# Reordered start-up: whole-piece loads per queue, interleaved first matmuls, deferred output stores and a later start for the second weight group

A Trainium2 kernel in raw Bass, reviewed for correctness before it was run.

## The reference

~~~python
import numpy as np
import jax
import jax.numpy as jnp
def _softmax(x, axis=-1):
    return jax.nn.softmax(x, axis=axis)
def _gelu(x):
    return jax.nn.gelu(x, approximate=True)
def _silu(x):
    return jax.nn.silu(x)
def _sigmoid(x):
    return jax.nn.sigmoid(x)
def _layernorm(x, axis=-1, eps=1e-05):
    m = jnp.mean(x, axis=axis, keepdims=True)
    v = jnp.var(x, axis=axis, keepdims=True)
    return (x - m) / jnp.sqrt(v + eps)
def _scatter_add(tgt, idx, src, axis=0):
    return tgt.at[idx].add(src)
def _segment_sum(src, seg, n):
    return jax.ops.segment_sum(src, seg, n)
kernel_name = 'mk_cond_resid_d2_seqx_r2_6278c0'
def setup_inputs(seed: int=0):
    np.random.seed(seed)
    _w = jnp.asarray
    def _rec_inputs():
        import jax
        import jax.numpy as jnp
        _rk = jax.random.key(seed)
        x = -7.109e-05 + 0.9999 * jax.random.normal(jax.random.fold_in(_rk, 1), (32, 128, 2048), jnp.float32)
        _lenS = 128 - jax.random.randint(jax.random.fold_in(_rk, 7), (32,), 0, max(1, 128 // 4) + 1, jnp.int32)
        _lenS2 = 128 - jax.random.randint(jax.random.fold_in(_rk, 8), (32,), 0, max(1, 128 // 4) + 1, jnp.int32)
        itok_B_0_15 = jax.random.randint(jax.random.fold_in(_rk, 11), (32,), 0, 16, jnp.int32)
        itok_B_3_7 = jax.random.randint(jax.random.fold_in(_rk, 12), (32,), 3, 8, jnp.int32)
        return (x, itok_B_0_15, itok_B_3_7)
    x, itok_B_0_15, itok_B_3_7 = _rec_inputs()
    def _L0_cond_setup():
        import jax, jax.numpy as jnp
        import numpy as np
        B, C, T = (64, 128, 2048)
        S, D = (16, 128)
        key = jax.random.key(seed)
        k1, k2, k3 = jax.random.split(key, 3)
        x = jax.random.normal(k1, (B, C, T), dtype=jnp.float32)
        condition = jax.random.randint(k2, (B,), 0, S, dtype=jnp.int64)
        bound = float(np.sqrt(6.0 / C))
        weights = jax.random.uniform(k3, (S, C, D), dtype=jnp.float32, minval=-bound, maxval=bound)
        return {'x': x, 'condition': condition, 'weights': weights}
    _L0_cond_all = _L0_cond_setup()
    _L0_cond_in = {k: v for k, v in _L0_cond_all.items() if k in ('weights',)}
    del _L0_cond_all
    def _L1_cond_setup():
        import jax, jax.numpy as jnp
        import numpy as np
        MAX_LORAS, OUT, IN = (8, 2048, 2048)
        B, S = (4, 1024)
        key = jax.random.key(seed)
        k1, k2, k3 = jax.random.split(key, 3)
        x = jax.random.normal(k1, (B, S, IN), dtype=jnp.float32)
        weight = jax.random.normal(k2, (MAX_LORAS, OUT, IN), dtype=jnp.float32) * 0.02
        adapter_ids = jax.random.randint(k3, (B,), 0, MAX_LORAS, dtype=jnp.int32)
        return {'x': x, 'weight': weight, 'adapter_ids': adapter_ids}
    _L1_cond_all = _L1_cond_setup()
    _L1_cond_in = {k: v for k, v in _L1_cond_all.items() if k in ('weight',)}
    del _L1_cond_all
    return {'x': x, 'itok_B_0_15': itok_B_0_15, 'itok_B_3_7': itok_B_3_7, 'L0_cond_weights': _L0_cond_in['weights'], 'L1_cond_weight': _L1_cond_in['weight']}
def reference(x, itok_B_0_15, itok_B_3_7, L0_cond_weights, L1_cond_weight):
    import jax
    import jax.numpy as jnp
    def _L0_cond_ref(x, condition, weights):
        import jax, jax.numpy as jnp
        import numpy as np
        B, C, T = (64, 128, 2048)
        S, D = (16, 128)
        W = weights[condition]
        return jnp.einsum('bct,bcd->bdt', x, W)
    def _L1_cond_ref(x, weight, adapter_ids):
        import jax, jax.numpy as jnp
        import numpy as np
        MAX_LORAS, OUT, IN = (8, 2048, 2048)
        B, S = (4, 1024)
        w = weight[adapter_ids]
        return jnp.einsum('bsi,boi->bso', x, w)
    x = x + _L0_cond_ref(x, itok_B_0_15, L0_cond_weights)
    x = x + _L1_cond_ref(x, L1_cond_weight, itok_B_3_7)
    return x
_drawn_inputs = setup_inputs
def setup_inputs(seed=0):
    import zlib
    import numpy as np
    out = dict(_drawn_inputs(seed))
    spreads = {}
    factors = {}
    for name, (base, spread) in spreads.items():
        noise = np.random.default_rng([zlib.crc32(name.encode()), seed]).standard_normal(out[name].shape)
        drawn = base * np.exp(spread * noise) if base else spread * noise
        out[name] = jnp.asarray(drawn.astype(out[name].dtype))
    for name, factor in factors.items():
        out[name] = (out[name] * factor).astype(out[name].dtype)
    return out
~~~

## The kernel before

This version passed the check below.

~~~python
from contextlib import ExitStack
import concourse.bass as bass
from concourse import mybir
F32 = mybir.dt.float32
F32R = mybir.dt.float32r
I32 = mybir.dt.int32
ALU = mybir.AluOpType
COPY = mybir.ActivationFunctionType.Copy
AX_X = mybir.AxisListType.X
ds = bass.ds
P = 128
B = 32
T = 2048
NC = 512
CHUNKS = T // NC
STEPS = CHUNKS * B
KB = T // P
SQ = 32
QUAD = P // SQ
PIECES = 4
KP = KB // PIECES
PF = SQ * KP
XF = T // QUAD
OA = NC // SQ
WBUF = KB * NC
HALF = KP * NC // 2
RAMP = 4
AHEAD = 2
UP, DOWN = (0, 1), (2, 3)
XQ = T // PIECES
EXPERTS = 8
MAXQ = 32
DMA = 16
def build(nc, x, cond, adapter, w0, w1, out):
    ctx = ExitStack()
    with ctx:
        def sb(name, shape, dt=F32):
            return ctx.enter_context(nc.sbuf_tensor(name, shape, dt))
        def ps(name, shape):
            return ctx.enter_context(nc.psum_tensor(name, shape, F32))
        def sem(name):
            return ctx.enter_context(nc.semaphore(name))
        w_high = sb("w_high", [P, 2 * WBUF], F32R)
        w_low = sb("w_low", [P, 2 * WBUF], F32R)
        w_nat = [sb(f"w_nat{s}", [P, OA * PF]) for s in range(2)]
        w_turn = [sb(f"w_turn{s}", [P, KP * NC]) for s in range(2)]
        x_nat = sb("x_nat", [P, QUAD * XF])
        x_turn = sb("x_turn", [P, KB * P])
        x_high = [sb(f"x_high{s}", [P, KB * P], F32R) for s in range(2)]
        x_low = [sb(f"x_low{s}", [P, KB * P], F32R) for s in range(2)]
        z_raw = sb("z_raw", [P, NC])
        z_high = sb("z_high", [P, NC], F32R)
        z_low = sb("z_low", [P, NC], F32R)
        a_full = [sb(f"a_full{s}", [P, P]) for s in range(2)]
        a_high = sb("a_high", [P, P], F32R)
        a_low = sb("a_low", [P, P], F32R)
        out_sb = [sb(f"out_sb{s}", [P, NC]) for s in range(2)]
        ident = sb("ident", [P, P])
        chunk_seq, counting, key_row, not_before, at_step, own, before, before_group, hot = (
            x_turn[:, i * P:(i + 1) * P] for i in range(9))
        by_group = hot[:, 0:2 * MAXQ]
        grid = x_turn[:, 9 * P:9 * P + EXPERTS * B].rearrange("p (e b) -> p e b", b=B)
        has = x_turn[:, 11 * P:11 * P + EXPERTS * B].rearrange("p (e b) -> p e b", b=B)
        small = x_turn[:, 13 * P:15 * P]
        counts, score, expert_no = (small[:, i * EXPERTS:(i + 1) * EXPERTS] for i in range(3))
        from_last, other, place, in_first, order = (small[:, 32 + i * B:32 + (i + 1) * B] for i in range(5))
        lead = small[0:1, 32 + 5 * B:32 + 5 * B + 8]
        part_i = sb("part_i", [P, 1], I32)
        seq_i = sb("seq_i", [P, 1], I32)
        quad_i = sb("quad_i", [P, 1], I32)
        ids_row = sb("ids_row", [P, B], I32)
        cond_i = sb("cond_i", [P, 1], I32)
        expert_i = sb("expert_i", [P, 1], I32)
        best_i = sb("best_i", [P, 1], I32)
        first_e = sb("first_e", [P, 1], I32)
        cols = sb("cols", [P, 16])
        COLS = ["seq", "cond", "result", "group", "first_row", "first_eye", "one",
                "quad", "key", "group_key", "rank", "start", "first", "row", "next_group", "expert"]
        def col(first, last=None):
            return cols[:, COLS.index(first):COLS.index(last or first) + 1]
        SEQ, COND, RESULT, GROUP = range(4)
        step_tab = sb("step_tab", [4, STEPS + 2], I32)
        buffer_tab = sb("buffer_tab", [4, STEPS + 2], I32)
        ROW, EYE, FIRST = range(3)
        group_tab = sb("group_tab", [3, 2 * MAXQ + 2], I32)
        first_row_tab = sb("first_row_tab", [1, 1], I32)
        first_seq_tab = sb("first_seq_tab", [1, 8], I32)
        z_ps = [ps(f"z_ps{s}", [P, NC]) for s in range(RAMP)]
        out_ps = ps("out_ps", [P, NC])
        group_ps, group_tab_ps, step_ps = z_ps[1][:, 0:1], z_ps[1][0:3, P:P + 2 * MAXQ], z_ps[0][0:4, 0:STEPS]
        ids_loaded = sem("ids_loaded")
        own_loaded = sem("own_loaded")
        consts_made = sem("consts_made")
        sort_step = sem("sort_step")
        sort_mm = sem("sort_mm")
        first_known = sem("first_known")
        tables_made = sem("tables_made")
        w_loaded = [sem(f"w_loaded{s}") for s in range(2)]
        w_diag = sem("w_diag")
        w_half_turned = sem("w_half_turned")
        w_turned = sem("w_turned")
        w_rounded = sem("w_rounded")
        w_ready = sem("w_ready")
        xq_loaded = [sem(f"xq_loaded{s}") for s in range(RAMP)]
        xq_turned = sem("xq_turned")
        xq_high_made = sem("xq_high_made")
        xq_split = sem("xq_split")
        x_loaded = sem("x_loaded")
        x_turned = sem("x_turned")
        x_high_made = sem("x_high_made")
        x_split = sem("x_split")
        a_loaded = [sem(f"a_loaded{s}") for s in range(2)]
        a_ready = sem("a_ready")
        a_high_made = sem("a_high_made")
        a_split = sem("a_split")
        gemm_done = sem("gemm_done")
        z_copied = sem("z_copied")
        z_split = sem("z_split")
        out_made = sem("out_made")
        out_copied = sem("out_copied")
        out_stored = [sem(f"out_stored{s}") for s in range(2)]
        ramp_high = [x_high[0][:], x_high[1][:]] + [w_high[:, WBUF + s * T:WBUF + (s + 1) * T] for s in (2, 3)]
        ramp_low = [x_low[0][:], x_low[1][:]] + [w_low[:, WBUF + s * T:WBUF + (s + 1) * T] for s in (2, 3)]
        block = ctx.enter_context(nc.Block())
        def by_step(eng, row, t, most, tab=step_tab):
            return eng.value_load(tab[row:row + 1, ds(t, 1)], min_val=0, max_val=most)
        def of_group(eng, row, q, most, least=0):
            return eng.value_load(group_tab[row:row + 1, ds(q, 1)], min_val=least, max_val=most)
        def count_groups(eng):
            return by_step(eng, GROUP, STEPS - 1, MAXQ - 1) + 1
        def load_sequence(eng, b):
            for j in range(QUAD):
                eng.dma_start(x_nat[j * SQ:(j + 1) * SQ, :].rearrange("p (a f) -> p a f", a=QUAD),
                              x[ds(b, 1), :, j * XF:(j + 1) * XF].rearrange("o (a p) f -> p (o a) f", p=SQ))\
                    .then_inc(x_loaded, DMA)
        rows = w1.rearrange("e o i -> (e o) i")
        def first_row(eng):
            return eng.value_load(first_row_tab[:], min_val=0, max_val=rows.shape[0] - NC)
        def first_seq(eng, s):
            return eng.value_load(first_seq_tab[:, s:s + 1], min_val=0, max_val=B - 1)
        def load_piece(eng, m, row, quads):
            chunk = rows[ds(row, NC), :].rearrange("(a p) i -> p a i", p=SQ)
            for j in quads:
                i0 = j * XF + m * PF
                eng.dma_start(w_nat[m % 2][j * SQ:(j + 1) * SQ, :].rearrange("p (a f) -> p a f", f=PF),
                              chunk[:, :, i0:i0 + PF]).then_inc(w_loaded[m % 2], DMA)
        def load_x_quarter(eng, m, s, b, quads):
            for j in quads:
                i0 = j * XF + m * PF
                eng.dma_start(x_nat[j * SQ:(j + 1) * SQ, s * XQ:(s + 1) * XQ].rearrange("p (a f) -> p a f", a=QUAD),
                              x[ds(b, 1), :, i0:i0 + PF].rearrange("o (a p) f -> p (o a) f", p=SQ))\
                    .then_inc(xq_loaded[s], DMA)
        @block.sync
        def _(sp):
            sp.dma_start(ids_row[:], adapter.partition_broadcast(P)).then_inc(ids_loaded, DMA)
            sp.dma_start(cond_i[:], bass.AP(cond.tensor, 0, [[0, CHUNKS], [1, B], [1, 1]])).then_inc(own_loaded, DMA)
            sp.dma_start(expert_i[:], bass.AP(adapter.tensor, 0, [[0, CHUNKS], [1, B], [1, 1]])).then_inc(own_loaded, DMA)
            sp.wait_ge(first_known, 1)
            row0 = first_row(sp)
            load_piece(sp, 0, row0, UP)
            sp.wait_ge(first_known, 2)
            seqs = {}
            for s in (0, 2):
                seqs[s] = first_seq(sp, s)
                load_x_quarter(sp, 0, s, seqs[s], UP + DOWN)
            for m in range(1, PIECES):
                sp.wait_ge(w_turned, m + 1)
                load_piece(sp, m, row0, UP + DOWN)
                for s in (0, 2):
                    sp.wait_ge(xq_turned, (m - 1) * RAMP + s + 1)
                    load_x_quarter(sp, m, s, seqs[s], UP + DOWN)
            sp.wait_ge(tables_made, 2)
            row1 = of_group(sp, ROW, 1, rows.shape[0] - NC)
            for i in range(AHEAD):
                b = by_step(sp, SEQ, RAMP + i, B - 1)
                for m in range(PIECES):
                    if i == 0:
                        sp.wait_ge(xq_turned, (PIECES - 1) * RAMP + m + 1)
                    else:
                        sp.wait_ge(x_turned, 2 * (RAMP + i - 1) + m // 2 + 1)
                    load_x_quarter(sp, m, m, b, UP + DOWN)
                sp.wait_ge(w_turned, PIECES + i + 1)
                load_piece(sp, i, row1, UP + DOWN)
            for m in range(AHEAD, PIECES):
                sp.wait_ge(w_turned, PIECES + m + 1)
                load_piece(sp, m, row1, UP + DOWN)
            with sp.Fori(2, count_groups(sp)) as q:
                row = of_group(sp, ROW, q, rows.shape[0] - NC)
                for m in range(PIECES):
                    sp.wait_ge(w_turned, q * PIECES + m + 1)
                    load_piece(sp, m, row, UP + DOWN)
        @block.gpsimd
        def _(pool):
            pool.sem_inc(x_split, 2 * RAMP)
            nc.gpsimd.iota(grid, [[1, EXPERTS], [0, B]], channel_multiplier=0,
                           allow_small_or_imprecise_dtypes=True).then_inc(consts_made, 1)
            nc.gpsimd.iota(expert_no, [[1, EXPERTS]], channel_multiplier=0,
                           allow_small_or_imprecise_dtypes=True).then_inc(consts_made, 1)
            nc.gpsimd.iota(from_last, [[-1, B]], base=B, channel_multiplier=0,
                           allow_small_or_imprecise_dtypes=True).then_inc(consts_made, 1)
            nc.gpsimd.memset(ident[:], 0.0).then_inc(consts_made, 1)
            nc.gpsimd.iota(chunk_seq.rearrange("p (c b) -> p c b", b=B), [[512, CHUNKS], [1, B]], channel_multiplier=0,
                           allow_small_or_imprecise_dtypes=True).then_inc(consts_made, 1)
            nc.gpsimd.iota(counting, [[1, P]], channel_multiplier=0,
                           allow_small_or_imprecise_dtypes=True).then_inc(consts_made, 1)
            nc.gpsimd.iota(part_i[:], [[0, 1]], channel_multiplier=1).then_inc(consts_made, 1)
            pool.wait_ge(consts_made, 4)
            nc.gpsimd.affine_select(out=ident[:], in_=ident[:], compare_op=ALU.not_equal, fill=1.0, base=0,
                                    pattern=[[-1, P]], channel_multiplier=1).then_inc(consts_made, 1)
            pool.wait_ge(consts_made, CONSTS)
            def x_rest(t, s, halves=(0, 1)):
                for h in halves:
                    half = slice(h * T // 2, (h + 1) * T // 2)
                    pool.wait_ge(x_high_made, t * 2 + (h + 1))
                    nc.gpsimd.tensor_tensor(x_low[s][:, half], x_turn[:, half], x_high[s][:, half], ALU.subtract)\
                        .then_inc(x_split, 1)
            def z_rest(t):
                pool.wait_ge(z_copied, 2 * t + 2)
                nc.gpsimd.tensor_tensor(z_low[:], z_raw[:], z_high[:], ALU.subtract).then_inc(z_split, 1)
            def add_eye(s, loads):
                pool.wait_ge(a_loaded[s], loads * DMA)
                nc.gpsimd.tensor_tensor(a_full[s][:], a_full[s][:], ident[:], ALU.add).then_inc(a_ready, 1)
            def a_rest(t, s):
                pool.wait_ge(a_high_made, t + 1)
                nc.gpsimd.tensor_tensor(a_low[:], a_full[s][:], a_high[:], ALU.subtract).then_inc(a_split, 1)
            for m in range(PIECES):
                for s in range(RAMP):
                    part = slice(m * XQ, (m + 1) * XQ)
                    pool.wait_ge(xq_high_made, m * RAMP + s + 1)
                    nc.gpsimd.tensor_tensor(ramp_low[s][:, part], x_turn[:, s * XQ:(s + 1) * XQ], ramp_high[s][:, part],
                                            ALU.subtract).then_inc(xq_split, 1)
                if m == 0:
                    add_eye(0, 1)
                if m == 1:
                    a_rest(0, 0)
                    add_eye(1, 1)
            z_rest(0)
            x_rest(4, 0, (0,))
            a_rest(1, 1)
            z_rest(1)
            x_rest(4, 0, (1,))
            add_eye(0, 2)
            a_rest(2, 0)
            z_rest(2)
            add_eye(1, 2)
            a_rest(3, 1)
            z_rest(3)
            x_rest(5, 1)
            add_eye(0, 3)
            a_rest(4, 0)
            with pool.Fori(RAMP // 2, STEPS // 2 - 1) as p:
                for s in (1, 0):
                    t = 2 * p + (2 - s)
                    z_rest(t - 1)
                    x_rest(t + 1, 1 - s)
                    add_eye(s, p + (2 - s))
                    a_rest(t, s)
            z_rest(STEPS - 2)
            add_eye(1, STEPS // 2)
            a_rest(STEPS - 1, 1)
        @block.scalar
        def _(act):
            act.sem_inc(out_copied, 1)
            act.sem_inc(x_loaded, (RAMP + AHEAD) * QUAD * DMA)
            act.sem_inc(x_high_made, 2 * RAMP)
            def load_x(t):
                load_sequence(act, by_step(act, SEQ, t, B - 1))
            def load_a(t, s):
                c = by_step(act, COND, t, w0.shape[0] - 1)
                act.dma_start(a_full[s][:], w0[ds(c, 1), :, :].rearrange("o c d -> (o c) d"))\
                    .then_inc(a_loaded[s], DMA)
            def take_x(t, s):
                for h in range(2):
                    half = slice(h * T // 2, (h + 1) * T // 2)
                    act.wait_ge(x_turned, t * 2 + (h + 1))
                    nc.scalar.activation(x_high[s][:, half], x_turn[:, half], COPY).then_inc(x_high_made, 1)
            def take_z(t, s, raw=True):
                act.wait_ge(gemm_done, t + 2)
                if raw:
                    nc.scalar.activation(z_raw[:], z_ps[s][:], COPY).then_inc(z_copied, 1)
                nc.scalar.activation(z_high[:], z_ps[s][:], COPY).then_inc(z_copied, 1)
            def take_out(t, s, stored):
                at = by_step(act, RESULT, t, B * P * T - NC)
                if stored is not None:
                    act.wait_ge(out_stored[s], stored * DMA)
                act.wait_ge(out_made, t + 1)
                nc.scalar.activation(out_sb[s][:], out_ps[:], COPY).then_inc(out_copied, 1)
                act.wait_ge(out_copied, t + 2)
                act.dma_start(bass.AP(out.tensor, at, [[T, P], [1, NC]]), out_sb[s][:]).then_inc(out_stored[s], DMA)
            def take_a(t, s):
                act.wait_ge(a_ready, t + 1)
                nc.scalar.activation(a_high[:], a_full[s][:], COPY).then_inc(a_high_made, 1)
            def beside(t, s, stored, more=True):
                take_z(t - 1, 1 - s)
                if more:
                    take_x(t + 1, 1 - s)
                    load_x(t + 2)
                    act.wait_ge(a_split, t)
                    load_a(t + 1, 1 - s)
                take_out(t - 1, 1 - s, stored)
                take_a(t, s)
            act.wait_ge(consts_made, CONSTS)
            nc.scalar.activation(out_sb[0][:, 0:1], ident[:, 0:1], COPY)
            act.wait_ge(first_known, 1)
            load_piece(act, 0, first_row(act), DOWN)
            act.wait_ge(first_known, 2)
            seqs = {}
            for s in (1, 3):
                seqs[s] = first_seq(act, s)
                load_x_quarter(act, 0, s, seqs[s], DOWN + UP)
            def round_w(m, h):
                if h == 0:
                    act.wait_ge(w_half_turned, m + 1)
                else:
                    act.wait_ge(w_turned, m + 3)
                at = m * KP * NC + h * HALF
                nc.scalar.activation(w_high[:, at:at + HALF], w_turn[m % 2][:, h * HALF:(h + 1) * HALF], COPY)\
                    .then_inc(w_rounded, 1)
            def round_x_quarter(m, s):
                act.wait_ge(xq_turned, m * RAMP + s + 1)
                nc.scalar.activation(ramp_high[s][:, m * XQ:(m + 1) * XQ], x_turn[:, s * XQ:(s + 1) * XQ], COPY)\
                    .then_inc(xq_high_made, 1)
            for m in range(PIECES):
                round_w(m, 0)
                round_x_quarter(m, 0)
                round_w(m, 1)
                for s in range(1, RAMP):
                    round_x_quarter(m, s)
                    if s in seqs and m < PIECES - 1:
                        load_x_quarter(act, m + 1, s, seqs[s], DOWN + UP)
                if m == 0:
                    act.wait_ge(tables_made, 2)
                    load_a(0, 0)
                    load_a(1, 1)
                if m == 1:
                    take_a(0, 0)
                if m == 2:
                    act.wait_ge(a_split, 1)
                    load_a(2, 0)
            take_z(0, 0)
            take_x(4, 0)
            take_out(0, 0, None)
            take_a(1, 1)
            act.wait_ge(out_made, 1)
            take_z(1, 1)
            act.wait_ge(a_split, 2)
            load_a(3, 1)
            take_out(1, 1, None)
            take_a(2, 0)
            act.wait_ge(out_made, 2)
            take_z(2, 2)
            take_x(5, 1)
            load_x(6)
            act.wait_ge(a_split, 3)
            load_a(4, 0)
            take_out(2, 0, 1)
            take_a(3, 1)
            act.wait_ge(out_made, 3)
            take_z(3, 3)
            act.wait_ge(a_split, 4)
            load_a(5, 1)
            take_out(3, 1, 1)
            take_a(4, 0)
            with act.Fori(RAMP // 2, STEPS // 2 - 1) as p:
                beside(2 * p + 1, 1, p)
                beside(2 * p + 2, 0, p)
            beside(STEPS - 1, 1, STEPS // 2 - 1, more=False)
            take_z(STEPS - 1, 1, raw=False)
            take_out(STEPS - 1, 1, STEPS // 2 - 1)
            for s in range(2):
                act.wait_ge(out_stored[s], STEPS // 2 * DMA)
        @block.vector
        def _(dve):
            done = [0]
            def link(instruction):
                done[0] += 1
                instruction.then_inc(sort_step, 1)
                dve.wait_ge(sort_step, done[0])
            dve.sem_inc(w_turned, 2)
            dve.sem_inc(x_turned, 2 * RAMP)
            nc.vector.memset(cols[:], 0.0).then_inc(sort_step, 1)
            nc.vector.memset(step_tab[:], 0).then_inc(sort_step, 1)
            done[0] = 2
            dve.wait_ge(consts_made, CONSTS)
            nc.vector.tensor_scalar(seq_i[:], part_i[:], B - 1, None, ALU.bitwise_and).then_inc(sort_step, 1)
            nc.vector.tensor_scalar(quad_i[:], part_i[:], P - B, None, ALU.bitwise_and).then_inc(sort_step, 1)
            done[0] += 2
            dve.wait_ge(sort_step, done[0])
            nc.vector.tensor_copy(col("seq"), seq_i[:]).then_inc(sort_step, 1)
            nc.vector.tensor_copy(col("quad"), quad_i[:]).then_inc(sort_step, 1)
            nc.vector.tensor_scalar(col("result"), quad_i[:], float(NC // B), None, ALU.mult).then_inc(sort_step, 1)
            nc.vector.memset(col("one"), 1.0).then_inc(sort_step, 1)
            done[0] += 4
            dve.wait_ge(sort_step, done[0])
            link(nc.vector.scalar_tensor_tensor(out=col("result"), in0=col("seq"), scalar=float(P * T),
                                                in1=col("result"), op0=ALU.mult, op1=ALU.add))
            dve.wait_ge(ids_loaded, DMA)
            link(nc.vector.tensor_tensor(has, ids_row[:].unsqueeze(1).to_broadcast([P, EXPERTS, B]), grid, ALU.is_equal))
            link(nc.vector.tensor_reduce(counts, has, AX_X, ALU.add))
            link(nc.vector.scalar_tensor_tensor(out=score, in0=counts, scalar=float(EXPERTS), in1=expert_no,
                                                op0=ALU.mult, op1=ALU.add))
            link(nc.vector.tensor_reduce(best_i[:], score, AX_X, ALU.max))
            link(nc.vector.tensor_scalar(first_e[:], best_i[:], EXPERTS - 1, None, ALU.bitwise_and))
            nc.vector.tensor_scalar(first_row_tab[:], first_e[0:1, :], T.bit_length() - 1, None, ALU.logical_shift_left)\
                .then_inc(first_known, 1)
            link(nc.vector.tensor_tensor(in_first, ids_row[:], first_e[:].to_broadcast([P, B]), ALU.is_equal))
            link(nc.vector.tensor_tensor(order, in_first, from_last, ALU.mult))
            link(nc.vector.max(lead, order[0:1, :]))
            nc.vector.tensor_scalar(first_seq_tab[:], lead, -1.0, float(B), ALU.mult, ALU.add).then_inc(first_known, 1)
            link(nc.vector.tensor_tensor(other, ids_row[:], first_e[:].to_broadcast([P, B]), ALU.not_equal))
            link(nc.vector.scalar_tensor_tensor(out=place, in0=ids_row[:], scalar=1.0, in1=other,
                                                op0=ALU.add, op1=ALU.mult))
            link(nc.vector.scalar_tensor_tensor(
                out=key_row.rearrange("p (c b) -> p c b", b=B),
                in0=place.unsqueeze(1).to_broadcast([P, CHUNKS, B]), scalar=float(B),
                in1=chunk_seq.rearrange("p (c b) -> p c b", b=B), op0=ALU.mult, op1=ALU.add))
            link(nc.vector.tensor_tensor(own, key_row, ident[:], ALU.mult))
            link(nc.vector.reduce_sum(col("key"), own, AX_X))
            nc.vector.tensor_scalar(before, key_row, col("key"), None, ALU.is_lt).then_inc(sort_step, 1)
            nc.vector.tensor_tensor(col("group_key"), col("key"), col("seq"), ALU.subtract).then_inc(sort_step, 1)
            nc.vector.tensor_scalar(not_before, key_row, col("key"), None, ALU.is_ge).then_inc(sort_step, 1)
            done[0] += 3
            dve.wait_ge(sort_step, done[0])
            nc.vector.tensor_scalar(before_group, key_row, col("group_key"), None, ALU.is_lt).then_inc(sort_step, 1)
            nc.vector.reduce_sum(col("rank"), before, AX_X).then_inc(sort_step, 1)
            done[0] += 2
            dve.wait_ge(sort_step, done[0])
            link(nc.vector.reduce_sum(col("start"), before_group, AX_X))
            link(nc.vector.tensor_tensor(col("first"), col("rank"), col("start"), ALU.is_equal))
            assert done[0] == RANKED
            nc.vector.tensor_scalar(at_step, counting, col("rank"), None, ALU.is_equal).then_inc(sort_step, 1)
            dve.wait_ge(own_loaded, 2 * DMA)
            nc.vector.tensor_copy(col("cond"), cond_i[:]).then_inc(sort_step, 1)
            nc.vector.tensor_copy(col("expert"), expert_i[:]).then_inc(sort_step, 1)
            nc.vector.tensor_scalar(col("row"), col("quad"), float(NC // B), None, ALU.mult).then_inc(sort_step, 1)
            nc.vector.tensor_tensor(col("first_eye"), col("quad"), col("first"), ALU.mult).then_inc(sort_step, 1)
            done[0] += 5
            dve.wait_ge(sort_step, done[0])
            link(nc.vector.scalar_tensor_tensor(out=col("row"), in0=col("expert"), scalar=float(T),
                                                in1=col("row"), op0=ALU.mult, op1=ALU.add))
            nc.vector.tensor_tensor(col("first_row"), col("row"), col("first"), ALU.mult).then_inc(sort_step, 1)
            dve.wait_ge(sort_mm, 1)
            nc.vector.tensor_scalar(col("group"), group_ps, -1.0, None, ALU.add).then_inc(sort_step, 1)
            nc.vector.tensor_copy(col("next_group"), group_ps).then_inc(sort_step, 1)
            done[0] += 3
            dve.wait_ge(sort_step, done[0])
            nc.vector.tensor_scalar(by_group[:, 0:MAXQ], counting[:, 0:MAXQ], col("group"), None,
                                    ALU.is_equal).then_inc(sort_step, 1)
            nc.vector.tensor_scalar(by_group[:, MAXQ:], counting[:, 0:MAXQ], col("next_group"), None,
                                    ALU.is_ge).then_inc(sort_step, 1)
            done[0] += 2
            assert done[0] == GROUPED
            dve.wait_ge(sort_mm, 2)
            nc.vector.tensor_copy(group_tab[:, 0:2 * MAXQ], group_tab_ps).then_inc(tables_made, 1)
            dve.wait_ge(sort_mm, 3)
            link(nc.vector.tensor_copy(step_tab[:, 0:STEPS], step_ps))
            nc.vector.tensor_scalar(buffer_tab[:], step_tab[:], 1, WBUF.bit_length() - 1, ALU.bitwise_and,
                                    ALU.logical_shift_left).then_inc(tables_made, 1)
            def add_identity(n, m, eye):
                squares = bass.AP(w_nat[m % 2], m * KP * PF, [[OA * PF, P], [PF + SQ, KP], [1, SQ]])
                one = ident[:, ds(eye, SQ)].unsqueeze(1).to_broadcast([P, KP, SQ])
                nc.vector.tensor_tensor(squares, squares, one, ALU.add).then_inc(w_diag, 1)
                dve.wait_ge(w_diag, n + 1)
            def turn(m, r0, r1):
                nat = w_nat[m % 2][:].rearrange("p (a r c) -> p r a c", r=KP, c=SQ)
                turned = w_turn[m % 2][:].rearrange("p (r a c) -> p r a c", r=KP, c=SQ)
                return nc.vector.transpose(turned[:, r0:r1], nat[:, r0:r1])
            def turn_x_by_quarters(i):
                for m in range(PIECES):
                    dve.wait_ge(xq_loaded[m], (PIECES + i + 1) * (QUAD * DMA))
                    if i == 0:
                        dve.wait_ge(xq_split, (PIECES - 1) * RAMP + m + 1)
                    else:
                        dve.wait_ge(x_split, 2 * (RAMP + i - 1) + m // 2 + 1)
                    part = slice(m * XQ, (m + 1) * XQ)
                    turned = nc.vector.transpose(x_turn[:, part].rearrange("p (k a c) -> p k a c", a=QUAD, c=SQ),
                                                 x_nat[:, part].rearrange("p (a k c) -> p k a c", a=QUAD, c=SQ))
                    if m % 2 == 1:
                        turned.then_inc(x_turned, 1)
            def turn_x(t, ahead):
                dve.wait_ge(x_loaded, t * (QUAD * DMA) + (ahead + 1) * (QUAD * DMA))
                for h in range(2):
                    blocks = slice(h * KB // 2, (h + 1) * KB // 2)
                    dve.wait_ge(x_split, t * 2 + (2 * ahead - 1 + h))
                    nc.vector.transpose(x_turn[:].rearrange("p (k a c) -> p k a c", a=QUAD, c=SQ)[:, blocks],
                                        x_nat[:].rearrange("p (a k c) -> p k a c", a=QUAD, c=SQ)[:, blocks])\
                        .then_inc(x_turned, 1)
            def turn_x_quarter(m, s):
                dve.wait_ge(xq_loaded[s], (m + 1) * (QUAD * DMA))
                if m > 0:
                    dve.wait_ge(xq_split, (m - 1) * RAMP + s + 1)
                part = slice(s * XQ, (s + 1) * XQ)
                nc.vector.transpose(x_turn[:, part].rearrange("p (k a c) -> p k a c", a=QUAD, c=SQ),
                                    x_nat[:, part].rearrange("p (a k c) -> p k a c", a=QUAD, c=SQ)).then_inc(xq_turned, 1)
            def low_half(m, h):
                at = m * KP * NC + h * HALF
                dve.wait_ge(w_rounded, 2 * m + h + 1)
                return nc.vector.tensor_tensor(w_low[:, at:at + HALF], w_turn[m % 2][:, h * HALF:(h + 1) * HALF],
                                               w_high[:, at:at + HALF], ALU.subtract)
            for m in range(PIECES):
                dve.wait_ge(w_loaded[m % 2], (m // 2 + 1) * (QUAD * DMA))
                add_identity(m, m, 0)
                if m >= 2:
                    dve.wait_ge(w_ready, m - 1)
                turn(m, 0, KP // 2).then_inc(w_half_turned, 1)
                turn_x_quarter(m, 0)
                turn(m, KP // 2, KP).then_inc(w_turned, 1)
                low_half(m, 0)
                turn_x_quarter(m, 1)
                low_half(m, 1).then_inc(w_ready, 1)
                turn_x_quarter(m, 2)
                turn_x_quarter(m, 3)
            def prepare(q, buf, eye, m):
                n = q * PIECES + m
                at = buf * WBUF + m * KP * NC
                high = w_high[:, at:at + KP * NC]
                low = w_low[:, at:at + KP * NC]
                dve.wait_ge(w_loaded[m % 2], (q * 2 + m // 2 + 1) * (QUAD * DMA))
                add_identity(n, m, eye)
                dve.wait_ge(w_ready, n - 1)
                turn(m, 0, KP).then_inc(w_turned, 1)
                dve.wait_ge(w_turned, n + 3)
                nc.vector.tensor_copy(high, w_turn[m % 2][:]).then_inc(w_rounded, 1)
                dve.wait_ge(w_rounded, n + PIECES + 1)
                nc.vector.tensor_tensor(low, w_turn[m % 2][:], high, ALU.subtract).then_inc(w_ready, 1)
            def turn_ahead(start, end):
                with dve.If(end > start):
                    with dve.Fori(start, end) as t:
                        turn_x(t, 2)
            def beside_first():
                eye = of_group(dve, EYE, 1, P - SQ)
                end = of_group(dve, FIRST, MAXQ + 1, STEPS - 1, RAMP)
                turn_x_by_quarters(0)
                prepare(1, 1, eye, 0)
                turn_x_by_quarters(1)
                prepare(1, 1, eye, 1)
                with dve.If(end > 4):
                    turn_x(4, 2)
                dve.wait_ge(gemm_done, 4)
                prepare(1, 1, eye, 2)
                with dve.If(end > 5):
                    turn_x(5, 2)
                dve.wait_ge(gemm_done, 5)
                prepare(1, 1, eye, 3)
                turn_ahead(6, end)
            def beside(q, buf):
                eye = of_group(dve, EYE, q + 1, P - SQ)
                start = of_group(dve, FIRST, q + MAXQ, STEPS - 1, RAMP)
                end = of_group(dve, FIRST, q + (MAXQ + 1), STEPS - 1, RAMP)
                dve.wait_ge(gemm_done, start + 1)
                for m in range(PIECES):
                    prepare(q + 1, buf, eye, m)
                    if m == 0:
                        turn_x(start, 2)
                    elif m < PIECES - 1:
                        with dve.If(end > start + m):
                            turn_x(start, m + 2)
                    else:
                        turn_ahead(start + m, end)
            beside_first()
            with dve.Fori(1, count_groups(dve) - 1, 2) as q:
                beside(q, 0)
                beside(q + 1, 1)
            last_start = of_group(dve, FIRST, count_groups(dve) + (MAXQ - 1), STEPS - 1, RAMP)
            turn_ahead(last_start, STEPS - 1)
            dve.wait_ge(z_copied, 2 * STEPS - 1)
            nc.vector.tensor_tensor(z_low[:], z_ps[1][:], z_high[:], ALU.subtract).then_inc(z_split, 1)
        @block.tensor
        def _(pe):
            pe.sem_inc(gemm_done, 1)
            pe.wait_ge(sort_step, RANKED)
            nc.tensor.matmul(group_ps, not_before, col("first"), start=True, stop=True).then_inc(sort_mm, 1)
            pe.wait_ge(sort_step, GROUPED)
            nc.tensor.matmul(group_tab_ps, col("first_row", "one"), by_group, start=True, stop=True).then_inc(sort_mm, 1)
            nc.tensor.matmul(step_ps, col("seq", "group"), at_step, start=True, stop=True).then_inc(sort_mm, 1)
            pe.wait_ge(tables_made, 2)
            def of_step(t):
                return by_step(pe, GROUP, t, MAXQ - 1), by_step(pe, GROUP, t, WBUF, buffer_tab)
            def high_passes(t, s, q, at, first=0, end=KB):
                for k in range(first, end):
                    if k % (KB // 2) == 0:
                        pe.wait_ge(x_high_made, t * 2 + (1 + 2 * k // KB))
                    if k % KP == 0:
                        pe.wait_ge(w_ready, q * PIECES + (k // KP + 1))
                    xs = x_high[s][:, k * P:(k + 1) * P]
                    nc.tensor.matmul(z_ps[s][:], xs, w_high[:, ds(at + k * NC, NC)], start=(k == 0), stop=False)
                    nc.tensor.matmul(z_ps[s][:], xs, w_low[:, ds(at + k * NC, NC)], start=False, stop=False)
            def low_pass(t, s, at):
                for k in range(KB):
                    if k % (KB // 2) == 0:
                        pe.wait_ge(x_split, t * 2 + (1 + 2 * k // KB))
                    xs = x_low[s][:, k * P:(k + 1) * P]
                    last = nc.tensor.matmul(z_ps[s][:], xs, w_high[:, ds(at + k * NC, NC)],
                                            start=False, stop=(k == KB - 1))
                last.then_inc(gemm_done, 1)
            def by_a(t, copies):
                pe.wait_ge(z_copied, copies)
                pe.wait_ge(a_split, t + 1)
                pe.wait_ge(out_copied, t + 1)
                nc.tensor.matmul(out_ps[:], a_high[:], z_high[:], start=True, stop=False)
                nc.tensor.matmul(out_ps[:], a_low[:], z_high[:], start=False, stop=False)
                pe.wait_ge(z_split, t + 1)
                nc.tensor.matmul(out_ps[:], a_high[:], z_low[:], start=False, stop=True).then_inc(out_made, 1)
            def step(t, s):
                q, at = of_step(t)
                high_passes(t, s, q, at)
                by_a(t - 1, t * 2)
                low_pass(t, s, at)
            def ramp_piece(m, s):
                ks = range(m * KP, (m + 1) * KP)
                pe.wait_ge(xq_high_made, m * RAMP + s + 1)
                for k in ks:
                    if k % (KP // 2) == 0:
                        pe.wait_ge(w_rounded, 2 * k // KP + 1)
                    nc.tensor.matmul(z_ps[s][:], ramp_high[s][:, k * P:(k + 1) * P], w_high[:, k * NC:(k + 1) * NC],
                                     start=(k == 0), stop=False)
                pe.wait_ge(xq_split, m * RAMP + s + 1)
                for k in ks:
                    nc.tensor.matmul(z_ps[s][:], ramp_low[s][:, k * P:(k + 1) * P], w_high[:, k * NC:(k + 1) * NC],
                                     start=False, stop=False)
                pe.wait_ge(w_ready, m + 1)
                for k in ks:
                    last = nc.tensor.matmul(z_ps[s][:], ramp_high[s][:, k * P:(k + 1) * P], w_low[:, k * NC:(k + 1) * NC],
                                            start=False, stop=(k == KB - 1))
                return last
            for m in range(PIECES - 1):
                for s in range(RAMP):
                    ramp_piece(m, s)
            for s in range(RAMP):
                if s == RAMP - 1:
                    by_a(0, 2)
                ramp_piece(PIECES - 1, s).then_inc(gemm_done, 1)
            q, at = of_step(RAMP)
            high_passes(RAMP, 0, q, at, 0, KP)
            by_a(1, 4)
            high_passes(RAMP, 0, q, at, KP, 3 * KP)
            by_a(2, 6)
            high_passes(RAMP, 0, q, at, 3 * KP)
            low_pass(RAMP, 0, at)
            by_a(3, 8)
            with nc.Fori(RAMP // 2, STEPS // 2 - 1, engines=(mybir.EngineType.PE,), hint_back_edge=True) as p:
                step(2 * p + 1, 1)
                step(2 * p + 2, 0)
            step(STEPS - 1, 1)
            by_a(STEPS - 1, 2 * STEPS - 1)
CONSTS = 8
RANKED = 29
GROUPED = 40
_INS = ["x", "itok_B_0_15", "itok_B_3_7", "L0_cond_weights", "L1_cond_weight"]
def kernel(**inputs):
    import numpy as np
    import concourse.bacc as bacc
    from concourse.bass_utils import run_bass_kernel_spmd
    nc = bacc.Bacc("TRN2", target_bir_lowering=False, num_devices=1, dynamic_dma_scratch_size=1024)
    arrays, args = {}, []
    for name in _INS:
        a = np.ascontiguousarray(inputs[name])
        arrays[f"in_{name}"] = a
        args.append(nc.dram_tensor(f"in_{name}", a.shape, mybir.dt.from_np(a.dtype), kind="ExternalInput").ap())
    args.append(nc.dram_tensor("out", (B, P, T), F32, kind="ExternalOutput").ap())
    build(nc, *args)
    r = run_bass_kernel_spmd(nc, [arrays], core_ids=[0])
    return r.results[0]["out"]
~~~

## The change

The change shortens the ramp before the steady loop. The scalar queue now loads the whole first weight piece while the sync queue loads the first x quarter, so that the vector and scalar engines can turn and round x before the weights arrive. The tensor engine interleaves its first products with whatever operand is ready. Output eviction is split from its store, and the loads and preparation of the second weight group are held back so that steps 4 to 6 get the bandwidth and engine time first.

~~~diff
--- before.py
+++ after.py
@@ -25,9 +25,9 @@
 WBUF = KB * NC
 HALF = KP * NC // 2
 RAMP = 4
 AHEAD = 2
-UP, DOWN = (0, 1), (2, 3)
+FORTH, BACK = (0, 2, 1, 3), (2, 0, 3, 1)
 XQ = T // PIECES
 EXPERTS = 8
 MAXQ = 32
 DMA = 16
@@ -154,22 +154,21 @@
         def _(sp):
             sp.dma_start(ids_row[:], adapter.partition_broadcast(P)).then_inc(ids_loaded, DMA)
             sp.dma_start(cond_i[:], bass.AP(cond.tensor, 0, [[0, CHUNKS], [1, B], [1, 1]])).then_inc(own_loaded, DMA)
             sp.dma_start(expert_i[:], bass.AP(adapter.tensor, 0, [[0, CHUNKS], [1, B], [1, 1]])).then_inc(own_loaded, DMA)
-            sp.wait_ge(first_known, 1)
+            sp.wait_ge(first_known, 2)
+            seqs = {0: first_seq(sp, 0)}
+            load_x_quarter(sp, 0, 0, seqs[0], FORTH)
             row0 = first_row(sp)
-            load_piece(sp, 0, row0, UP)
-            sp.wait_ge(first_known, 2)
-            seqs = {}
-            for s in (0, 2):
-                seqs[s] = first_seq(sp, s)
-                load_x_quarter(sp, 0, s, seqs[s], UP + DOWN)
+            seqs[2] = first_seq(sp, 2)
+            sp.wait_ge(w_loaded[0], QUAD * DMA)
+            load_x_quarter(sp, 0, 2, seqs[2], FORTH)
             for m in range(1, PIECES):
                 sp.wait_ge(w_turned, m + 1)
-                load_piece(sp, m, row0, UP + DOWN)
+                load_piece(sp, m, row0, FORTH)
                 for s in (0, 2):
                     sp.wait_ge(xq_turned, (m - 1) * RAMP + s + 1)
-                    load_x_quarter(sp, m, s, seqs[s], UP + DOWN)
+                    load_x_quarter(sp, m, s, seqs[s], FORTH)
             sp.wait_ge(tables_made, 2)
             row1 = of_group(sp, ROW, 1, rows.shape[0] - NC)
             for i in range(AHEAD):
                 b = by_step(sp, SEQ, RAMP + i, B - 1)
@@ -177,19 +176,19 @@
                     if i == 0:
                         sp.wait_ge(xq_turned, (PIECES - 1) * RAMP + m + 1)
                     else:
                         sp.wait_ge(x_turned, 2 * (RAMP + i - 1) + m // 2 + 1)
-                    load_x_quarter(sp, m, m, b, UP + DOWN)
-                sp.wait_ge(w_turned, PIECES + i + 1)
-                load_piece(sp, i, row1, UP + DOWN)
-            for m in range(AHEAD, PIECES):
+                    load_x_quarter(sp, m, m, b, FORTH)
+            for m in range(PIECES):
+                if m == 1:
+                    sp.wait_ge(x_loaded, (RAMP + AHEAD + 1) * (QUAD * DMA))
                 sp.wait_ge(w_turned, PIECES + m + 1)
-                load_piece(sp, m, row1, UP + DOWN)
+                load_piece(sp, m, row1, FORTH)
             with sp.Fori(2, count_groups(sp)) as q:
                 row = of_group(sp, ROW, q, rows.shape[0] - NC)
                 for m in range(PIECES):
                     sp.wait_ge(w_turned, q * PIECES + m + 1)
-                    load_piece(sp, m, row, UP + DOWN)
+                    load_piece(sp, m, row, FORTH)
         @block.gpsimd
         def _(pool):
             pool.sem_inc(x_split, 2 * RAMP)
             nc.gpsimd.iota(grid, [[1, EXPERTS], [0, B]], channel_multiplier=0,
@@ -233,20 +232,20 @@
                     add_eye(0, 1)
                 if m == 1:
                     a_rest(0, 0)
                     add_eye(1, 1)
+            add_eye(0, 2)
             z_rest(0)
-            x_rest(4, 0, (0,))
+            x_rest(4, 0)
             a_rest(1, 1)
             z_rest(1)
-            x_rest(4, 0, (1,))
-            add_eye(0, 2)
             a_rest(2, 0)
             z_rest(2)
             add_eye(1, 2)
+            x_rest(5, 1, (0,))
             a_rest(3, 1)
             z_rest(3)
-            x_rest(5, 1)
+            x_rest(5, 1, (1,))
             add_eye(0, 3)
             a_rest(4, 0)
             with pool.Fori(RAMP // 2, STEPS // 2 - 1) as p:
                 for s in (1, 0):
@@ -278,14 +277,16 @@
                 act.wait_ge(gemm_done, t + 2)
                 if raw:
                     nc.scalar.activation(z_raw[:], z_ps[s][:], COPY).then_inc(z_copied, 1)
                 nc.scalar.activation(z_high[:], z_ps[s][:], COPY).then_inc(z_copied, 1)
-            def take_out(t, s, stored):
+            def evict(t, s, stored):
                 at = by_step(act, RESULT, t, B * P * T - NC)
                 if stored is not None:
                     act.wait_ge(out_stored[s], stored * DMA)
                 act.wait_ge(out_made, t + 1)
                 nc.scalar.activation(out_sb[s][:], out_ps[:], COPY).then_inc(out_copied, 1)
+                return at
+            def store(t, s, at):
                 act.wait_ge(out_copied, t + 2)
                 act.dma_start(bass.AP(out.tensor, at, [[T, P], [1, NC]]), out_sb[s][:]).then_inc(out_stored[s], DMA)
             def take_a(t, s):
                 act.wait_ge(a_ready, t + 1)
@@ -296,19 +297,17 @@
                     take_x(t + 1, 1 - s)
                     load_x(t + 2)
                     act.wait_ge(a_split, t)
                     load_a(t + 1, 1 - s)
-                take_out(t - 1, 1 - s, stored)
+                store(t - 1, 1 - s, evict(t - 1, 1 - s, stored))
                 take_a(t, s)
             act.wait_ge(consts_made, CONSTS)
             nc.scalar.activation(out_sb[0][:, 0:1], ident[:, 0:1], COPY)
             act.wait_ge(first_known, 1)
-            load_piece(act, 0, first_row(act), DOWN)
+            load_piece(act, 0, first_row(act), BACK)
             act.wait_ge(first_known, 2)
-            seqs = {}
-            for s in (1, 3):
-                seqs[s] = first_seq(act, s)
-                load_x_quarter(act, 0, s, seqs[s], DOWN + UP)
+            seqs = {s: first_seq(act, s) for s in (1, 3)}
+            load_x_quarter(act, 0, 1, seqs[1], BACK)
             def round_w(m, h):
                 if h == 0:
                     act.wait_ge(w_half_turned, m + 1)
                 else:
@@ -320,15 +319,20 @@
                 act.wait_ge(xq_turned, m * RAMP + s + 1)
                 nc.scalar.activation(ramp_high[s][:, m * XQ:(m + 1) * XQ], x_turn[:, s * XQ:(s + 1) * XQ], COPY)\
                     .then_inc(xq_high_made, 1)
             for m in range(PIECES):
+                if m == 0:
+                    round_x_quarter(m, 0)
                 round_w(m, 0)
-                round_x_quarter(m, 0)
+                if m > 0:
+                    round_x_quarter(m, 0)
                 round_w(m, 1)
                 for s in range(1, RAMP):
                     round_x_quarter(m, s)
+                    if m == 0 and s == 1:
+                        load_x_quarter(act, 0, 3, seqs[3], BACK)
                     if s in seqs and m < PIECES - 1:
-                        load_x_quarter(act, m + 1, s, seqs[s], DOWN + UP)
+                        load_x_quarter(act, m + 1, s, seqs[s], BACK)
                 if m == 0:
                     act.wait_ge(tables_made, 2)
                     load_a(0, 0)
                     load_a(1, 1)
@@ -338,36 +342,37 @@
                     act.wait_ge(a_split, 1)
                     load_a(2, 0)
             take_z(0, 0)
             take_x(4, 0)
-            take_out(0, 0, None)
+            at = evict(0, 0, None)
             take_a(1, 1)
-            act.wait_ge(out_made, 1)
             take_z(1, 1)
+            store(0, 0, at)
             act.wait_ge(a_split, 2)
             load_a(3, 1)
-            take_out(1, 1, None)
+            at = evict(1, 1, None)
             take_a(2, 0)
-            act.wait_ge(out_made, 2)
             take_z(2, 2)
+            store(1, 1, at)
             take_x(5, 1)
             load_x(6)
             act.wait_ge(a_split, 3)
             load_a(4, 0)
-            take_out(2, 0, 1)
+            at = evict(2, 0, 1)
             take_a(3, 1)
-            act.wait_ge(out_made, 3)
             take_z(3, 3)
+            store(2, 0, at)
             act.wait_ge(a_split, 4)
             load_a(5, 1)
-            take_out(3, 1, 1)
+            at = evict(3, 1, 1)
             take_a(4, 0)
+            store(3, 1, at)
             with act.Fori(RAMP // 2, STEPS // 2 - 1) as p:
                 beside(2 * p + 1, 1, p)
                 beside(2 * p + 2, 0, p)
             beside(STEPS - 1, 1, STEPS // 2 - 1, more=False)
             take_z(STEPS - 1, 1, raw=False)
-            take_out(STEPS - 1, 1, STEPS // 2 - 1)
+            store(STEPS - 1, 1, evict(STEPS - 1, 1, STEPS // 2 - 1))
             for s in range(2):
                 act.wait_ge(out_stored[s], STEPS // 2 * DMA)
         @block.vector
         def _(dve):
@@ -497,17 +502,23 @@
                 dve.wait_ge(w_rounded, 2 * m + h + 1)
                 return nc.vector.tensor_tensor(w_low[:, at:at + HALF], w_turn[m % 2][:, h * HALF:(h + 1) * HALF],
                                                w_high[:, at:at + HALF], ALU.subtract)
             for m in range(PIECES):
+                if m == 0:
+                    turn_x_quarter(m, 0)
                 dve.wait_ge(w_loaded[m % 2], (m // 2 + 1) * (QUAD * DMA))
                 add_identity(m, m, 0)
                 if m >= 2:
                     dve.wait_ge(w_ready, m - 1)
                 turn(m, 0, KP // 2).then_inc(w_half_turned, 1)
-                turn_x_quarter(m, 0)
+                if m > 0:
+                    turn_x_quarter(m, 0)
                 turn(m, KP // 2, KP).then_inc(w_turned, 1)
+                if m == 0:
+                    turn_x_quarter(m, 1)
                 low_half(m, 0)
-                turn_x_quarter(m, 1)
+                if m > 0:
+                    turn_x_quarter(m, 1)
                 low_half(m, 1).then_inc(w_ready, 1)
                 turn_x_quarter(m, 2)
                 turn_x_quarter(m, 3)
             def prepare(q, buf, eye, m):
@@ -530,10 +541,11 @@
             def beside_first():
                 eye = of_group(dve, EYE, 1, P - SQ)
                 end = of_group(dve, FIRST, MAXQ + 1, STEPS - 1, RAMP)
                 turn_x_by_quarters(0)
+                turn_x_by_quarters(1)
+                dve.wait_ge(z_split, RAMP)
                 prepare(1, 1, eye, 0)
-                turn_x_by_quarters(1)
                 prepare(1, 1, eye, 1)
                 with dve.If(end > 4):
                     turn_x(4, 2)
                 dve.wait_ge(gemm_done, 4)
@@ -605,26 +617,39 @@
                 q, at = of_step(t)
                 high_passes(t, s, q, at)
                 by_a(t - 1, t * 2)
                 low_pass(t, s, at)
+            def x_by_w(xs, ws, m, s, halves, stop=False):
+                for k in range(m * KP + halves[0] * KP // 2, m * KP + (halves[-1] + 1) * KP // 2):
+                    if ws is w_high and xs is ramp_high and k % (KP // 2) == 0:
+                        pe.wait_ge(w_rounded, 2 * k // KP + 1)
+                    last = nc.tensor.matmul(z_ps[s][:], xs[s][:, k * P:(k + 1) * P], ws[:, k * NC:(k + 1) * NC],
+                                            start=(k == 0 and ws is w_high and xs is ramp_high),
+                                            stop=(stop and k == KB - 1))
+                return last
+            def high_high(m, s, halves=(0, 1)):
+                pe.wait_ge(xq_high_made, m * RAMP + s + 1)
+                x_by_w(ramp_high, w_high, m, s, halves)
+            def low_high(m, s, halves=(0, 1)):
+                pe.wait_ge(xq_split, m * RAMP + s + 1)
+                x_by_w(ramp_low, w_high, m, s, halves)
+            def high_low(m, s):
+                pe.wait_ge(w_ready, m + 1)
+                return x_by_w(ramp_high, w_low, m, s, (0, 1), stop=True)
             def ramp_piece(m, s):
-                ks = range(m * KP, (m + 1) * KP)
-                pe.wait_ge(xq_high_made, m * RAMP + s + 1)
-                for k in ks:
-                    if k % (KP // 2) == 0:
-                        pe.wait_ge(w_rounded, 2 * k // KP + 1)
-                    nc.tensor.matmul(z_ps[s][:], ramp_high[s][:, k * P:(k + 1) * P], w_high[:, k * NC:(k + 1) * NC],
-                                     start=(k == 0), stop=False)
-                pe.wait_ge(xq_split, m * RAMP + s + 1)
-                for k in ks:
-                    nc.tensor.matmul(z_ps[s][:], ramp_low[s][:, k * P:(k + 1) * P], w_high[:, k * NC:(k + 1) * NC],
-                                     start=False, stop=False)
-                pe.wait_ge(w_ready, m + 1)
-                for k in ks:
-                    last = nc.tensor.matmul(z_ps[s][:], ramp_high[s][:, k * P:(k + 1) * P], w_low[:, k * NC:(k + 1) * NC],
-                                            start=False, stop=(k == KB - 1))
-                return last
-            for m in range(PIECES - 1):
+                high_high(m, s)
+                low_high(m, s)
+                return high_low(m, s)
+            for h in range(2):
+                high_high(0, 0, (h,))
+                low_high(0, 0, (h,))
+            high_high(0, 1)
+            high_low(0, 0)
+            low_high(0, 1)
+            high_low(0, 1)
+            for s in range(2, RAMP):
+                ramp_piece(0, s)
+            for m in range(1, PIECES - 1):
                 for s in range(RAMP):
                     ramp_piece(m, s)
             for s in range(RAMP):
                 if s == RAMP - 1:
~~~

## The check

The check is the build for the chip, then a run in the instruction-level simulator with its race detector on. The run must end, and the outputs must be finite and agree with the reference within bounds. The ways it can end:

A. it passes
B. a data race: two accesses to the same memory (SBUF, PSUM or DRAM) that nothing orders, a PSUM bank conflict among them
C. a semaphore race: a wait that different increments can meet, or an increment or clear that is not ordered with a wait and can change what the wait sees
D. deadlock or hang: instructions wait on each other for ever, whether the build finds the cycle, the simulator stops, or the run times out
E. NaN or inf turns up in an output or on the way
F. wrong values: finite, but they differ from the reference by more than the check allows
G. a read of memory that was never written or still holds another tile's data, or an access out of bounds
H. the build refuses the kernel: no space, an operand or instruction that the hardware rules do not allow, or a check of the builder such as low-precision accumulation
I. the chip stops the program with an error

## The review, before the run

**Quads and load counts.** `FORTH` and `BACK` each name all four quads, so every load adds 4×16 = 64. Piece 0 now comes wholly from `load_piece(act, 0, first_row(act), BACK)`, so `w_loaded[0]` still reaches 64. SP's new `sp.wait_ge(w_loaded[0], QUAD * DMA)` can be met only by those four DMAs. Piece 2, the next to increment it, is issued later by SP itself. No use of `UP`, `DOWN` or `take_out` remains.

**x_turn as sorting scratch.** `turn_x_quarter(0, 0)` now runs right after the tables and overwrites `counting`, `key_row` and `not_before`. The vector engine has already passed `dve.wait_ge(sort_mm, 3)`, so the PE reads are over. `sort_mm` 2 follows `sort_step` ≥ `GROUPED`, so its own reads are over too. Safe.

**First piece.**
- DVE keeps the order s = 0, 1, 2, 3, so `xq_turned` keeps its meaning.
- ACT loads quarter 3 after `round_x_quarter(0, 1)` and before it waits for `xq_turned` ≥ 4, so there is no cycle.
- ACT reloads quarter 1 after `xq_turned` ≥ 2, when its reader is done.

**PE ramp.**
- `x_by_w` with halves (0,) and (1,) covers k = 0–1 and 2–3, waiting for `w_rounded` ≥ 1 and ≥ 2.
- `start` is true only for k = 0 of high×high. `stop` is true only for k = 15 of high×low.
- `z_ps[0]` and `z_ps[1]` are separate 2 KiB banks, so the interleaved groups do not disturb each other.
- `high_low(0, 0)` waits for `w_ready` ≥ 1.

**Removed `act.wait_ge(out_made, …)`.** `evict(t)` waits for `out_made` ≥ t+1 before the following `take_a` and `take_z`. `by_a(t)` has then finished with `a_high`, `a_low`, `z_high` and `z_low`. Because `by_a(t)` waited for `z_split`, the pool has also read `z_raw`. Every wait removed was already implied.

**Deferred stores.** `store(0)` precedes `evict(2,0,1)`, and `store(1)` precedes `evict(3,1,1)`. Both `store(2)` and `store(3)` precede the loop's waits for 32. Each store waits for `out_copied` ≥ t+2 before any later evict can raise it. Each `at` is consumed before it is rebound.

**Pool order.**
- `add_eye` still runs 0, 1, 0, 1, 0, so `a_ready` 1 to 5 match `take_a`.
- `add_eye(0, 2)` needs `load_a(2, 0)`, which ACT issues at m == 2 after `a_split` ≥ 1.
- `x_rest(5, 1, (0,))` writes `x_low[1]` after ACT has passed `gemm_done` ≥ 4, so ramp 1 has finished with it.
- The split halves still raise `x_split` in order, to 11 and 12.

**Least trusted: the new cross waits, `dve.wait_ge(z_split, RAMP)` and `sp.wait_ge(x_loaded, …)`.**
- `z_split` = 4 needs `z_rest(3)`, so it needs `take_z(3)`, `evict(2)`, `by_a(2)` and `take_x(5)`.
- `take_x(5)` needs `x_turned` ≥ 12, from `turn_x_by_quarters(1)`, now placed before the wait. SP now issues its loads before any group 1 weight.
- That turn needs `x_split` 9 and 10, from `x_rest(4, 0)`, which waits on nothing from `prepare`.
- `by_a(2)` follows part of step 4, which waits on `w_ready` for its group. Ids span five values, so the commonest occurs at least 7 times. Steps 4 to 6 are therefore in group 0 and need no prepared group 1.
- SP waits for `x_loaded` ≥ 7×64 = 448. The seed is 384, and `load_x(6)` adds 64 after `take_x(5)`, independent of piece 1.
- `load_x(7)` follows `turn_x(4, 2)`, which follows `prepare(…, 1)`, which needs SP past this wait. No other increment can meet it.
- A fifth `z_split` increment may land before DVE looks, but the first four all come in order from the pool. The earlier `gemm_done` waits had the same shape.

**Buffer 1.** Pieces 2 and 3 alias `ramp_high[2]` and `ramp_high[3]`. The waits for `gemm_done` 4 and 5 remain, and pieces 0 and 1 do not alias.

**Reuse of w_nat and x_nat.** SP keeps the `w_turned`, `xq_turned` and `x_turned` waits. `load_x(6)` follows `x_turned` ≥ 12.

**Numerics.** The same products are summed in a slightly different order.

Chances: A 91, B 3, C 2, D 2, E 0.3, F 0.7, G 0.4, H 0.5, I 0.1.
Forecast: A

## The result

The version passed the check.

## An earlier try

An earlier version of this change failed with a semaphore race:

~~~text
SemaphoreRace: SP (I-3573) waits for semaphore $107 w_loaded0 >= 32, which can be met by Activation (I-894) (incremented it to 16), Activation (I-897) (incremented it to 32) and also by Activation (I-902) (incremented it to 48), Activation (I-907) (incremented it to 64): on hardware the wait may pass after either.
~~~

From that version to this one:

~~~diff
--- before.py
+++ after.py
@@ -160,7 +160,7 @@
             load_x_quarter(sp, 0, 0, seqs[0], FORTH)
             row0 = first_row(sp)
             seqs[2] = first_seq(sp, 2)
-            sp.wait_ge(w_loaded[0], 2 * DMA)
+            sp.wait_ge(w_loaded[0], QUAD * DMA)
             load_x_quarter(sp, 0, 2, seqs[2], FORTH)
             for m in range(1, PIECES):
                 sp.wait_ge(w_turned, m + 1)
~~~

## Which parts matter

Each of these was run through the same check:

- the change without its part at lines 501 to 626 (from `dve.wait_ge(w_loaded[m % 2], (m // 2 + 1) * (QUAD * DMA))`) of the kernel before: passed the check

## Why

**Pacing on the weight load.** `load_piece(act, 0, first_row(act), BACK)` issues four DMAs of 16, so `w_loaded[0]` reaches 64. SP's `sp.wait_ge(w_loaded[0], QUAD * DMA)` asks for all 64, and the next load on that semaphore is piece 2, later in SP's own program.

The earlier try decides this place. It waited for `2 * DMA`, and the tool reported that 32 "can be met by" the DMAs that brought the count to 16 and 32 and also by those that brought it to 48 and 64. Four DMAs in flight share one semaphore, so only the total has one meaning. By the code the wait only paces SP, since the load after it writes `x_nat` and not `w_nat`. The check refused it all the same.

**Waiting for `z_split`.** In `beside_first`, `turn_x_by_quarters(1)` stands before `dve.wait_ge(z_split, RAMP)`.
- The fourth increment is `z_rest(3)`, which needs `take_z(3)` on ACT.
- ACT runs `take_x(5, 1)` before that, and it waits for `x_turned` 11 and 12.
- Those two come from `turn_x_by_quarters(1)`.

Had the wait come first, the vector engine would have waited for ACT while ACT waited for a later line of the vector engine (not run).

**Waiting for `x_loaded`.** The seed is (4+2)×64 = 384 and SP waits for 448, which `load_x(6)` supplies after `take_x(5, 1)`. That does not need group 1's piece 1. `load_x(7)` comes after `turn_x(4, 2)`, which stands behind `prepare(1, 1, eye, 1)` and so behind this SP wait. No other increment can meet 448. A wait for 512 here would have closed a cycle (not run).

**Interleaved accumulation.** `start=(k == 0 and ws is w_high and xs is ramp_high)` fires once per `z_ps[s]`, and each `z_ps[s]` fills one 2 KiB bank. With plain `k == 0`, `low_high(0, 0, (0,))` would have restarted the sum and lost the first products (not run).

**Deferred stores.** `store(0, 0, at)` stands before `evict(2, 0, 1)`, which waits for `out_stored[0]` ≥ 16. `store(1, 1, at)` stands before `evict(3, 1, 1)` in the same way. In the other order ACT would wait for a DMA it had not yet issued (not run).

**Removed `out_made` waits.** `evict(t, …)` still has `act.wait_ge(out_made, t + 1)` ahead of the next `take_a` and `take_z`. `a_high`, `z_high` and `z_raw` are therefore not overwritten early.

**The partial run.** The change without its part at lines 501 to 626 also passed. By the diff, that part holds the new vector-engine order, the `z_split` wait and the split tensor ramp. The new load order, pool order and deferred stores therefore pass with the old vector and tensor code too, and that combination needs no `z_split` wait. Whether the new vector order passes without it was not run.

**Not settled.** Apart from the 32-for-64 wait, no run isolates a single wait, and every slip named above is read from the code.

## On a chip

The skill page on DMA says that several engines each add to the semaphore and that only the full count means all data has landed; the waits the change adds on DMA semaphores ask for full totals, so they fit that rule. The page also says that DMAs issued from different engines share the same 16 DMA engines, so whether the new load order saves time, or how arrival times shift on a chip, is shown by nothing here.

## The review in hindsight

The forecast was right. The deciding step was tracing the two new cross waits to their sources: `z_split` 4 back through `take_x(5)` to a turn "now placed before the wait", and `x_loaded` 448 to `load_x(6)` alone, with `load_x(7)` held behind the same wait. That closed both deadlock and a second source for the count.

It also noted that SP's wait on `w_loaded[0]` "can be met only by those four DMAs". This is the spot where the earlier try failed by asking for 32, and the review's count of 64 is what separates the two versions.

On the `z_split` wait it added that "The earlier `gemm_done` waits had the same shape", which is true but is a likeness. The ground itself, given in the sentence before it, is that the first four increments all come from the pool in order.

## What to carry to other kernels

When several DMAs in flight add to one semaphore, wait only for their full total, even if the wait is there merely to pace an engine: 32 of 64 was refused and 64 passed. When a change adds a wait to hold work back, trace the awaited count through every engine to its source, and check that no step on the way stands after the new wait in the waiter's own program. Then check that the next increment of that semaphore cannot arrive early from a second source.
